# A change to a kernel

A Trainium2 kernel in raw Bass. Each change is traced through the code before it is run; then its result is given, and at the end why.

## The reference

~~~python
import numpy as np
import jax
import jax.numpy as jnp
def _softmax(x, axis=-1):
    return jax.nn.softmax(x, axis=axis)
def _gelu(x):
    return jax.nn.gelu(x, approximate=True)
def _silu(x):
    return jax.nn.silu(x)
def _sigmoid(x):
    return jax.nn.sigmoid(x)
def _layernorm(x, axis=-1, eps=1e-05):
    m = jnp.mean(x, axis=axis, keepdims=True)
    v = jnp.var(x, axis=axis, keepdims=True)
    return (x - m) / jnp.sqrt(v + eps)
def _scatter_add(tgt, idx, src, axis=0):
    return tgt.at[idx].add(src)
def _segment_sum(src, seg, n):
    return jax.ops.segment_sum(src, seg, n)
kernel_name = 'mk_gnn_preln_d1_gnn_r8_7851a4'
def setup_inputs(seed: int=0):
    np.random.seed(seed)
    _w = jnp.asarray
    def _rec_inputs():
        import jax
        import jax.numpy as jnp
        _gk = jax.random.key(seed)
        x = -0.000202 + 1 * jax.random.normal(jax.random.fold_in(_gk, 1), (12500, 128), jnp.float32)
        src = jax.random.randint(jax.random.fold_in(_gk, 2), (200000,), 0, 12500, jnp.int32)
        dst = jnp.minimum((12500 * jax.random.uniform(jax.random.fold_in(_gk, 3), (200000,)) ** 2.0).astype(jnp.int32), 99999)
        _o = jnp.argsort(dst, stable=True)
        src = src[_o]
        dst = dst[_o]
        return (x, src, dst)
    x, src, dst = _rec_inputs()
    def _L0_gnn_setup():
        import jax, jax.numpy as jnp
        import numpy as np
        N, E = (6250, 100000)
        IN_C, HID, OUT_C = (128, 256, 128)
        EPS = 1e-05
        def _sage_conv(x, src, dst, Wl, bl, Wr):
            agg = jax.ops.segment_sum(x[src], dst, num_segments=x.shape[0])
            deg = jax.ops.segment_sum(jnp.ones_like(dst, dtype=x.dtype), dst, num_segments=x.shape[0])
            mean = agg / jnp.maximum(deg, 1.0)[:, None]
            return mean @ Wl + bl + x @ Wr
        def _batchnorm(x, g, b):
            m = jnp.mean(x, axis=0)
            v = jnp.mean((x - m) ** 2, axis=0)
            return (x - m) * jax.lax.rsqrt(v + EPS) * g + b
        key = jax.random.key(seed)
        ks = jax.random.split(key, 16)
        x = jax.random.normal(ks[0], (N, IN_C), dtype=jnp.float32)
        edge_index = jax.random.randint(ks[1], (2, E), 0, N, dtype=jnp.int64)
        def lin(k, fan_in, fan_out):
            bound = 1.0 / np.sqrt(fan_in)
            return jax.random.uniform(k, (fan_in, fan_out), jnp.float32, -bound, bound)
        return {'x': x, 'edge_index': edge_index, 'Wl0': lin(ks[2], IN_C, HID), 'bl0': jnp.zeros((HID,), jnp.float32), 'Wr0': lin(ks[3], IN_C, HID), 'g0': jnp.ones((HID,), jnp.float32), 'b0': jnp.zeros((HID,), jnp.float32), 'Wl1': lin(ks[4], HID, HID), 'bl1': jnp.zeros((HID,), jnp.float32), 'Wr1': lin(ks[5], HID, HID), 'g1': jnp.ones((HID,), jnp.float32), 'b1': jnp.zeros((HID,), jnp.float32), 'Wl2': lin(ks[6], HID, OUT_C), 'bl2': jnp.zeros((OUT_C,), jnp.float32), 'Wr2': lin(ks[7], HID, OUT_C)}
    _L0_gnn_all = _L0_gnn_setup()
    _L0_gnn_in = {k: v for k, v in _L0_gnn_all.items() if k in ('Wl0', 'bl0', 'Wr0', 'g0', 'b0', 'Wl1', 'bl1', 'Wr1', 'g1', 'b1', 'Wl2', 'bl2', 'Wr2')}
    del _L0_gnn_all
    return {'x': x, 'src': src, 'dst': dst, 'L0_gnn_Wl0': _L0_gnn_in['Wl0'], 'L0_gnn_bl0': _L0_gnn_in['bl0'], 'L0_gnn_Wr0': _L0_gnn_in['Wr0'], 'L0_gnn_g0': _L0_gnn_in['g0'], 'L0_gnn_b0': _L0_gnn_in['b0'], 'L0_gnn_Wl1': _L0_gnn_in['Wl1'], 'L0_gnn_bl1': _L0_gnn_in['bl1'], 'L0_gnn_Wr1': _L0_gnn_in['Wr1'], 'L0_gnn_g1': _L0_gnn_in['g1'], 'L0_gnn_b1': _L0_gnn_in['b1'], 'L0_gnn_Wl2': _L0_gnn_in['Wl2'], 'L0_gnn_bl2': _L0_gnn_in['bl2'], 'L0_gnn_Wr2': _L0_gnn_in['Wr2']}
def reference(x, src, dst, L0_gnn_Wl0, L0_gnn_bl0, L0_gnn_Wr0, L0_gnn_g0, L0_gnn_b0, L0_gnn_Wl1, L0_gnn_bl1, L0_gnn_Wr1, L0_gnn_g1, L0_gnn_b1, L0_gnn_Wl2, L0_gnn_bl2, L0_gnn_Wr2):
    import jax
    import jax.numpy as jnp
    def _L0_gnn_ref(x, edge_index, Wl0, bl0, Wr0, g0, b0, Wl1, bl1, Wr1, g1, b1, Wl2, bl2, Wr2):
        import jax, jax.numpy as jnp
        import numpy as np
        N, E = (6250, 100000)
        IN_C, HID, OUT_C = (128, 256, 128)
        EPS = 1e-05
        def _sage_conv(x, src, dst, Wl, bl, Wr):
            agg = jax.ops.segment_sum(x[src], dst, num_segments=x.shape[0])
            deg = jax.ops.segment_sum(jnp.ones_like(dst, dtype=x.dtype), dst, num_segments=x.shape[0])
            mean = agg / jnp.maximum(deg, 1.0)[:, None]
            return mean @ Wl + bl + x @ Wr
        def _batchnorm(x, g, b):
            m = jnp.mean(x, axis=0)
            v = jnp.mean((x - m) ** 2, axis=0)
            return (x - m) * jax.lax.rsqrt(v + EPS) * g + b
        src, dst = (edge_index[0], edge_index[1])
        h = _sage_conv(x, src, dst, Wl0, bl0, Wr0)
        h = jax.nn.relu(_batchnorm(h, g0, b0))
        h = _sage_conv(h, src, dst, Wl1, bl1, Wr1)
        h = jax.nn.relu(_batchnorm(h, g1, b1))
        return _sage_conv(h, src, dst, Wl2, bl2, Wr2)
    edge_index = jnp.stack([src, dst])
    h = jnp.maximum(_layernorm(x, axis=-1), 0.0)
    x = x + _L0_gnn_ref(h, edge_index, L0_gnn_Wl0, L0_gnn_bl0, L0_gnn_Wr0, L0_gnn_g0, L0_gnn_b0, L0_gnn_Wl1, L0_gnn_bl1, L0_gnn_Wr1, L0_gnn_g1, L0_gnn_b1, L0_gnn_Wl2, L0_gnn_bl2, L0_gnn_Wr2)
    return x
_drawn_inputs = setup_inputs
def setup_inputs(seed=0):
    import zlib
    import numpy as np
    out = dict(_drawn_inputs(seed))
    spreads = {'L0_gnn_bl0': (0.0, 0.1),
     'L0_gnn_g0': (1.0, 0.2),
     'L0_gnn_b0': (0.0, 0.1),
     'L0_gnn_bl1': (0.0, 0.1),
     'L0_gnn_g1': (1.0, 0.2),
     'L0_gnn_b1': (0.0, 0.1),
     'L0_gnn_bl2': (0.0, 0.1)}
    factors = {}
    for name, (base, spread) in spreads.items():
        noise = np.random.default_rng([zlib.crc32(name.encode()), seed]).standard_normal(out[name].shape)
        drawn = base * np.exp(spread * noise) if base else spread * noise
        out[name] = jnp.asarray(drawn.astype(out[name].dtype))
    for name, factor in factors.items():
        out[name] = (out[name] * factor).astype(out[name].dtype)
    return out
~~~

## The kernel

This version passes the check below. Parts that the changes do not touch are left out, as marked.

~~~python
import concourse.bass as bass
from concourse import mybir
from contextlib import ExitStack
P = 128
NODES = 12500
EDGES = 200000
IN_C, HID, OUT_C = 128, 256, 128
EPS = 1e-5
BLOCKS = -(-NODES // P)
PADDED = BLOCKS * P
LAST_ROWS = NODES - (BLOCKS - 1) * P
TILES = -(-EDGES // P)
WALK = TILES + BLOCKS - 1
KCH = -(-WALK // P)
STEPS = KCH * P
HALF = 8
PER_IT = 2 * HALF
ITERS = -(-TILES // PER_IT)
MAIN = ITERS * PER_IT
LATE = STEPS - MAIN
FULL_C = TILES // P
FULL_TILES = EDGES // P - FULL_C * P
LEFT = EDGES % P
TAB_ROWS = STEPS
PAD_EDGES = TAB_ROWS * P - EDGES
BUCKETS = BLOCKS + 1
NO_NODE = 1 << 20
CH = 2 * P
CHUNKS = PADDED // CH
DEPTH = 4
TURNS = (CHUNKS - 1) // DEPTH
GROUPS = 4
OUT_PARTS = 7
LAST_COLS = NODES - (CHUNKS - 1) * CH
def gnn_kernel(nc, x, src, dst, Wl0, bl0, Wr0, g0, b0, Wl1, bl1, Wr1, g1, b1, Wl2, bl2, Wr2, out):
# ... lines 36 to 38 left out
    ALU = mybir.AluOpType
    ACT = mybir.ActivationFunctionType
    ds = bass.ds
    ctx = ExitStack()
    with ctx:
        def sb(name, shape, dt=f32):
            return ctx.enter_context(nc.sbuf_tensor(name, shape, dt))
        def sem(name):
            return ctx.enter_context(nc.semaphore(name))
        def dram(name, shape, dt=f32):
            return nc.dram_tensor(name, shape, dt, kind="Internal").ap()
# ... lines 50 to 55 left out
        big = sb("big", [P, 3, PADDED])
        ring = sb("ring", [P, PER_IT, HID])
# ... lines 58 to 62 left out
        w0 = sb("w0", [P, 2, HID])
# ... lines 64 to 88 left out
        bn_tmp = sb("bn_tmp", [P, 2])
        outside = sb("outside", [P, 1], i32)
        row_stage = ring[:, 0:2 * DEPTH, :].rearrange("p (u j) c -> p u j c", u=DEPTH)
        h_stage = ring[:, 2 * DEPTH:4 * DEPTH, :].rearrange("p (u j) c -> p u j c", u=DEPTH)
        src_nat = big[:, 2, 0:STEPS].bitcast(i32)
        dst_nat = big[:, 2, STEPS:2 * STEPS].bitcast(i32)
        src_f = big[:, 2, 2 * STEPS:3 * STEPS]
# ... lines 96 to 103 left out
        in_bucket, counts, base, before, earlier, bucket_no = (sort_area[:, k, 0:BUCKETS] for k in range(6))
# ... lines 105 to 111 left out
        x_nat = big[:, 1, :].rearrange("p (b f) -> p b f", f=IN_C)
        ps = ctx.enter_context(nc.psum_tensor("ps", [P, 8, 512], f32))
# ... lines 114 to 118 left out
        s_x = [sem(f"s_x{g}") for g in range(GROUPS)]
# ... lines 120 to 141 left out
        s_edges = sem("s_edges")
# ... lines 143 to 148 left out
        s_h0 = sem("s_h0")
        s_h0T = sem("s_h0T")
        s_h0ev = sem("s_h0ev")
        s_h0_out = [sem(f"s_h0_out{u}") for u in range(DEPTH)]
        s_tables = sem("s_tables")
        s_zero = sem("s_zero")
        s_idx = sem("s_idx")
# ... lines 156 to 158 left out
        s_sum = sem("s_sum")
# ... lines 160 to 166 left out
        s_summed = sem("s_summed")
# ... lines 168 to 171 left out
        s_inv_all = [sem(f"s_inv_all{g}") for g in range(GROUPS)]
        s_mean = sem("s_mean")
        s_zmm = sem("s_zmm")
        s_z = sem("s_z")
# ... lines 176 to 185 left out
        s_h2 = sem("s_h2")
# ... lines 187 to 190 left out
        s_x_again = sem("s_x_again")
        s_fin = sem("s_fin")
        s_finT = sem("s_finT")
        s_res = sem("s_res")
        s_out = sem("s_out")
        def chunks_of(u):
            return TURNS + (1 if u < CHUNKS - TURNS * DEPTH else 0)
        def each_chunk(eng, body, before=None):
            for g in range(GROUPS if before else 1):
                first, last = (g * TURNS // GROUPS, (g + 1) * TURNS // GROUPS) if before else (0, TURNS)
                if before:
                    before(g)
                if g == 0:
                    for u in range(DEPTH):
                        body(u, u, 0)
                with eng.Fori(max(first, 1), last) as t:
                    for u in range(DEPTH):
                        body(t * DEPTH + u, u, t)
            body(CHUNKS - 1, 0, TURNS)
        def group(g):
            return g * TURNS // GROUPS * DEPTH, CHUNKS if g == GROUPS - 1 else (g + 1) * TURNS // GROUPS * DEPTH
        def wait(eng, s, value):
            if not isinstance(value, int) or value > 0:
                eng.wait_ge(s, value)
        def last_chunk(n):
            return isinstance(n, int) and n == CHUNKS - 1
        def if_irregular(eng):
            eng.wait_ge(s_outside, 1)
            return eng.If(nc.values_load(outside[0:1, 0:1], engines=[eng.engine], min_val=0, max_val=STEPS * P) > 0)
        block = ctx.enter_context(nc.Block())
        @block.sync
        def _(sp):
            sp.wait_ge(s_pads, 5)
# ... lines 224 to 229 left out
                sp.dma_start(nat[FULL_TILES:FULL_TILES + 1, FULL_C * P:FULL_C * P + LEFT],
                             edges[EDGES - LEFT:EDGES].rearrange("(a n) -> a n", a=1)).then_inc(loaded, 16)
            for g in range(GROUPS):
                first, end = (2 * n for n in group(g))
                full = min(end, BLOCKS - 1)
                sp.dma_start(x_nat[:, first:full, :],
                             x[first * P:full * P, :].rearrange("(b p) f -> p b f", p=P)).then_inc(s_x[g], 16)
            sp.dma_start(x_nat[0:LAST_ROWS, BLOCKS - 1, :], x[(BLOCKS - 1) * P:NODES, :]).then_inc(s_x[GROUPS - 1], 16)
            with if_irregular(sp):
                flat = [tab.rearrange("t e -> (t e)") for tab in (src_tab, dst_tab)]
# ... lines 240 to 261 left out
            def store_h0(n, u, t):
                sp.wait_ge(s_h0, (n + 1) * 2)
                sp.dma_start(tb0[:, ds(n * 2, 2), :],
                             h_stage[:, u, 0, :].rearrange("p (j f) -> p j f", j=2)).then_inc(s_h0_out[u], 16)
            each_chunk(sp, store_h0)
            for u in range(DEPTH):
                sp.wait_ge(s_h0_out[u], 16 * chunks_of(u))
            sp.sem_inc(s_tables, 1)
            sp.wait_ge(s_summed, 1)
            sp.dma_start(degree_dram.rearrange("(a n) -> a n", a=1), big[0:1, 2, :]).then_inc(s_degree_out, 16)
            sp.wait_ge(s_degree_out, 16)
            sp.dma_start(degrees[:, :], degree_dram.rearrange("(p j) -> p j", j=BLOCKS)).then_inc(s_degree, 16)
            sp.wait_ge(s_inv, 1)
            sp.dma_start(inverse_dram.rearrange("(p j) -> p j", j=BLOCKS), degrees[:, :]).then_inc(s_inv_out, 16)
            sp.wait_ge(s_inv_out, 16)
            for g in range(GROUPS):
# ... lines 278 to 282 left out
            def store_1(n, u, t):
                sp.wait_ge(s_rowev, n + 1)
                sp.dma_start(tb1[:, ds(n * 2, 2), :], row_stage[:, u]).then_inc(s_row_out[u], 16)
# ... lines 286 to 290 left out
            def store_2(n, u, t):
                sp.wait_ge(s_pev, n + 1)
                sp.dma_start(tb2[:, ds(n * 2, 2), :],
                             row_stage[:, u, 0, :].rearrange("p (j f) -> p j f", j=2)).then_inc(s_p_out[u], 16)
            each_chunk(sp, store_2)
            for u in range(DEPTH):
                sp.wait_ge(s_p_out[u], 16 * chunks_of(u))
            sp.sem_inc(s_tables, 1)
            sp.wait_ge(s_h2, 2 * CHUNKS)
            body_rows = (BLOCKS - 1) * P
            sp.dma_start(x_nat[:, 0:BLOCKS - 1, :],
                         x[0:body_rows, :].rearrange("(b p) f -> p b f", p=P)).then_inc(s_x_again, 16)
            sp.dma_start(x_nat[0:LAST_ROWS, BLOCKS - 1, :], x[body_rows:NODES, :]).then_inc(s_x_again, 16)
            for part in range(OUT_PARTS):
                first, end = (b * BLOCKS // OUT_PARTS // 2 * 2 for b in (part, part + 1))
                sp.wait_ge(s_res, end // 2)
                full = min(end, BLOCKS - 1)
                sp.dma_start(out[first * P:full * P, :].rearrange("(b p) f -> p b f", p=P),
                             x_nat[:, first:full, :]).then_inc(s_out, 16)
            sp.dma_start(out[body_rows:NODES, :], x_nat[0:LAST_ROWS, BLOCKS - 1, :]).then_inc(s_out, 16)
            sp.wait_ge(s_out, 16 * (OUT_PARTS + 1))
        @block.gpsimd
        def _(pool):
            pool.memset(pads[:, 0, :], 0).then_inc(s_pads, 1)
            pool.memset(pads[:, 1, :], NO_NODE).then_inc(s_pads, 1)
            pool.memset(dst_nat[:, FULL_C * P:(FULL_C + 1) * P], NO_NODE).then_inc(s_pads, 1)
            pool.memset(src_nat[:, FULL_C * P:(FULL_C + 1) * P], 0).then_inc(s_pads, 1)
            pool.memset(x_nat[:, BLOCKS - 1, :], 0.0).then_inc(s_pads, 1)
            f = dict(allow_small_or_imprecise_dtypes=True)
            pool.iota(iota_row[:, :], [[1, P]], base=0, channel_multiplier=0, **f).then_inc(s_const, 1)
            pool.iota(part_col[:, :], [[0, 1]], base=0, channel_multiplier=1, **f).then_inc(s_const, 1)
            pool.iota(block_end[:, :], [[P, BLOCKS - 1]], base=P, channel_multiplier=0, **f).then_inc(s_const, 1)
            pool.iota(block_no[:, :], [[1, BLOCKS - 1]], base=0, channel_multiplier=0, **f).then_inc(s_const, 1)
            pool.iota(step_no[:, :], [[P, KCH]], base=0, channel_multiplier=1, **f).then_inc(s_const, 1)
            pool.memset(ones[:, :], 1.0).then_inc(s_const, 1)
            with if_irregular(pool):
                with pool.Fori(0, TAB_ROWS) as t:
                    pool.wait_ge(s_place, t + 1)
                    pool.sem_inc(s_begin, 1)
                    for k, tab in enumerate((src_tab, dst_tab)):
                        pool.indirect_dma_start(
                            out=tab[0:TAB_ROWS, :].rearrange("t (e a) -> (t e) a", a=1),
                            out_offset=bass.IndirectOffsetOnAxis(ap=place_i.bitcast(u32), axis=0),
                            in_=moved[:, k:k + 1], in_offset=None).then_inc(s_moved, 16)
                    pool.wait_ge(s_moved, t * 32 + 32)
                pool.sem_inc(s_order, 1)
                pool.wait_ge(s_ids, 1)
                for c in range(KCH):
                    for tab, nat in ((src_tab, src_nat), (dst_tab, dst_nat)):
                        pool.indirect_dma_start(
                            out=nat[:, c * P:(c + 1) * P], out_offset=None, in_=tab[:, :],
                            in_offset=bass.IndirectOffsetOnAxis(ap=tile_no[:, c:c + 1].bitcast(u32), axis=0),
                        ).then_inc(s_nat, 16)
            pool.wait_ge(s_edges, 2)
            pool.memset(big[:, 2, :], 0.0).then_inc(s_zero, 1)
            for layer in range(3):
                width = table[layer].shape[1]
                pool.wait_ge(s_tables, layer + 1)
                with pool.Fori(0, ITERS) as i:
                    for h in range(2):
                        pool.wait_ge(s_idx, i * 2 + (2 * ITERS * layer + h + 1))
                        pool.sem_inc(s_half, 1)
                        for j in range(HALF):
                            pool.indirect_dma_start(
                                out=ring[:, h * HALF + j, 0:width], out_offset=None, in_=table[layer][:, :],
                                in_offset=bass.IndirectOffsetOnAxis(ap=idx_now[:, h, j:j + 1].bitcast(u32), axis=0),
                            ).then_inc(s_rows[h], 16)
                with if_irregular(pool):
                    with pool.Fori(LATE * layer, LATE * (layer + 1)) as t:
                        pool.wait_ge(s_late_idx, t + 1)
                        pool.sem_inc(s_late_begin, 1)
                        pool.indirect_dma_start(
                            out=ring[:, 0, 0:width], out_offset=None, in_=table[layer][:, :],
                            in_offset=bass.IndirectOffsetOnAxis(ap=idx_now[:, 0, 0:1].bitcast(u32), axis=0),
                        ).then_inc(s_late_rows, 16)
        @block.scalar
        def _(act):
            for k, w in enumerate((Wl0, Wr0)):
                act.dma_start(w0[:, k, :], w).then_inc(s_weights, 16)
            for k, w in enumerate((Wl1, Wr1)):
                act.dma_start(w1[:, k], w.rearrange("(k p) n -> p k n", p=P)).then_inc(s_weights, 16)
            for k, w in enumerate((Wl2, Wr2)):
                act.dma_start(w2[:, :, k * OUT_C:(k + 1) * OUT_C],
                              w.rearrange("(k p) n -> p k n", p=P)).then_inc(s_weights, 16)
            with nc.allow_non_contiguous_dma(reason="vectors over the features"):
                for k, v in enumerate((bl0, g0, b0, bl1, g1, b1)):
                    act.dma_start(cols[:, k, :], v.rearrange("(m p) -> p m", p=P)).then_inc(s_weights, 16)
                act.dma_start(bl2_col[:, :], bl2.rearrange("(p a) -> p a", a=1)).then_inc(s_weights, 16)
            def group_sd(g):
                first, end = (2 * n for n in group(g))
                act.wait_ge(s_var, g + 1)
                nc.scalar.activation(rstd[:, first:end], rstd[:, first:end], ACT.Sqrt).then_inc(s_sd, 1)
                act.wait_ge(s_lncoef, g + 1)
            def evacuate_h0(n, u):
                act.wait_ge(s_h0T, n + 1)
                nc.scalar.activation(big[:, 0, ds(n * CH, CH)], ps[:, u, 0:CH], ACT.Copy).then_inc(s_h0ev, 1)
            def normalise(n, u, t):
                wait(act, s_h0T, n - (DEPTH - 1))
                wait(act, s_h0_out[u], t * 16)
                for j in range(2):
                    b = n * 2 + j
                    nc.scalar.activation(h_stage[:, u, 0, j * P:(j + 1) * P],
                                         x_nat[:, ds(b, 1), :].rearrange("p a f -> p (a f)"), ACT.Relu,
                                         bias=nbias[:, ds(b, 1)], scale=rstd[:, ds(b, 1)]).then_inc(s_h0, 1)
                if not isinstance(n, int) or n >= 2:
                    evacuate_h0(n - 2, (u - 2) % DEPTH)
            act.wait_ge(s_edges, 2)
            each_chunk(act, normalise, before=group_sd)
            for n in range(CHUNKS - 2, CHUNKS):
                evacuate_h0(n, n % DEPTH)
            def stage_indices(layer):
                with act.Fori(0, ITERS) as i:
                    for h in range(2):
                        act.wait_ge(s_sum, i * 2 + (2 * ITERS * layer + h + 1))
                        nc.scalar.activation(idx_now[:, h, :], idx_all[:, ds(i * PER_IT + h * HALF, HALF)],
                                             ACT.Copy).then_inc(s_idx, 1)
            act.wait_ge(s_weights, 16 * 13)
            stage_indices(0)
            def evacuate_z(n, u, t):
                act.wait_ge(s_zmm, n + 1)
                for m in range(2):
                    nc.scalar.activation(big[:, m, ds(n * CH, CH)], ps[:, u, m * CH:(m + 1) * CH], ACT.Identity,
                                         bias=cols[:, 0, m:m + 1]).then_inc(s_z, 1)
            each_chunk(act, evacuate_z)
            def batch_norm_sd(layer):
                act.wait_ge(s_bnvar, layer + 1)
                nc.scalar.activation(bn_tmp[:, :], bn_tmp[:, :], ACT.Sqrt).then_inc(s_bnsd, 1)
                act.wait_ge(s_bn, layer + 1)
            def relu_chunk(n, u, staged):
                for m in range(2):
                    nc.scalar.activation(h_stage[:, u, m, :], big[:, m, ds(n * CH, CH)], ACT.Relu,
                                         bias=bn_shift[:, m:m + 1], scale=bn_scale[:, m:m + 1]).then_inc(staged, 1)
            def relu_1(n, u, t):
                wait(act, s_selfmm, n - (DEPTH - 1))
                relu_chunk(n, u, s_h)
# ... lines 426 to 429 left out
            def relu_2(n, u, t):
                wait(act, s_pmm, n - (DEPTH - 1))
                relu_chunk(n, u, s_h2)
# ... lines 433 to 437 left out
            def stage_result(n, u, t):
                wait(act, s_finT, n - (DEPTH - 1))
                nc.scalar.activation(h_stage[:, u, 0, :], big[:, 0, ds(n * CH, CH)], ACT.Copy).then_inc(s_fin, 1)
            each_chunk(act, stage_result)
        @block.tensor
        def _(pe):
# ... lines 444 to 462 left out
            for k, nat in enumerate((src_f, rel_f)):
                for c in range(KCH):
                    last = nc.tensor.transpose(ps[:, 4 * k + c // 4, (c % 4) * P:(c % 4 + 1) * P],
                                               nat[:, c * P:(c + 1) * P], ident[:, :])
                last.then_inc(s_edgeT, 1)
            def transpose_h0(n, u, t):
                pe.wait_ge(s_h0, (n + 1) * 2)
                wait(pe, s_h0ev, n - (DEPTH - 1))
                for j in range(2):
                    last = nc.tensor.transpose(ps[:, u, j * P:(j + 1) * P], h_stage[:, u, 0, j * P:(j + 1) * P],
                                               ident[:, :])
                last.then_inc(s_h0T, 1)
            pe.wait_ge(s_edges, 2)
            each_chunk(pe, transpose_h0)
            pe.wait_ge(s_h0ev, CHUNKS)
            def sum_edges(layer):
                with pe.Fori(0, ITERS) as i:
                    for h in range(2):
                        pe.wait_ge(s_hot, i * 2 + (2 * ITERS * layer + h + 1))
                        pe.wait_ge(s_rows[h], i * (16 * HALF) + 16 * HALF * (ITERS * layer + 1))
                        pe.wait_ge(s_acc, i * PER_IT + (PER_IT * ITERS * layer + HALF * (h + 1)))
                        for j in range(HALF):
                            k = h * HALF + j
                            step = ps[:, k // 2, (k % 2) * 256:(k % 2) * 256 + 256]
                            if layer == 2:
                                last = nc.tensor.matmul(step[:, 0:P], ring[:, k, 0:OUT_C], onehot[:, k, :],
                                                        start=True, stop=True)
                                continue
                            second = ones[:, :] if layer == 0 else ring[:, k, P:2 * P]
                            nc.tensor.matmul(step[:, 0:P], ring[:, k, 0:P], onehot[:, k, :], start=True, stop=True)
                            last = nc.tensor.matmul(step[:, P:2 * P], second, onehot[:, k, :], start=True, stop=True)
                        last.then_inc(s_sum, 1)
                with if_irregular(pe):
                    with pe.Fori(LATE * layer, LATE * (layer + 1)) as t:
                        pe.wait_ge(s_late_rows, t * 16 + 16)
                        pe.wait_ge(s_late_hot, t + 1)
                        nc.tensor.matmul(ps[:, 0, 0:P], ring[:, 0, 0:P], onehot[:, 0, :], start=True, stop=True)
                        second = ones[:, :] if layer == 0 else ring[:, 0, P:2 * P]
                        nc.tensor.matmul(ps[:, 0, P:2 * P], second, onehot[:, 0, :], start=True,
                                         stop=True).then_inc(s_late_sum, 1)
            sum_edges(0)
            pe.wait_ge(s_weights, 16 * 13)
            def z_chunk(n, u, t):
                pe.wait_ge(s_mean, n + 1)
                wait(pe, s_z, (n - (DEPTH - 1)) * 2)
                for m in range(2):
                    zm = ps[:, u, m * CH:(m + 1) * CH]
                    nc.tensor.matmul(zm, w0[:, 0, m * P:(m + 1) * P], big[:, 1, ds(n * CH, CH)], start=True, stop=False)
                    last = nc.tensor.matmul(zm, w0[:, 1, m * P:(m + 1) * P], big[:, 0, ds(n * CH, CH)],
                                            start=False, stop=True)
                last.then_inc(s_zmm, 1)
            each_chunk(pe, z_chunk)
            pe.wait_ge(s_z, 2 * CHUNKS)
            def rows_and_self(n, u, t):
                pe.wait_ge(s_h, (n + 1) * 2)
                wait(pe, s_rowev, n - (DEPTH - 1))
                for j in range(2):
                    for k in range(2):
                        last = nc.tensor.matmul(ps[:, u, j * HID:(j + 1) * HID], h_stage[:, u, k, j * P:(j + 1) * P],
                                                w1[:, 0, k, :], start=(k == 0), stop=(k == 1))
                last.then_inc(s_rowmm, 1)
                wait(pe, s_selfev, (n - (DEPTH - 1)) * 2)
                for m in range(2):
                    for k in range(2):
                        last = nc.tensor.matmul(ps[:, 4 + u, m * CH:(m + 1) * CH], w1[:, 1, k, m * P:(m + 1) * P],
                                                h_stage[:, u, k, :], start=(k == 0), stop=(k == 1))
                last.then_inc(s_selfmm, 1)
# ... lines 530 to 533 left out
            def rows_2(n, u, t):
                pe.wait_ge(s_h2, (n + 1) * 2)
                wait(pe, s_self2, n - (DEPTH - 1))
                for j in range(2):
                    for k in range(2):
                        nc.tensor.matmul(ps[:, u, j * OUT_C:(j + 1) * OUT_C], h_stage[:, u, k, j * P:(j + 1) * P],
                                         w2[:, k, 0:OUT_C], start=(k == 0), stop=(k == 1))
                for k in range(2):
                    last = nc.tensor.matmul(ps[:, 4 + u, 0:CH], w2[:, k, OUT_C:2 * OUT_C], h_stage[:, u, k, :],
                                            start=(k == 0), stop=(k == 1))
                last.then_inc(s_pmm, 1)
# ... lines 545 to 547 left out
            def transpose_result(n, u, t):
                pe.wait_ge(s_fin, n + 1)
                wait(pe, s_res, n - (DEPTH - 1))
                for j in range(2):
                    last = nc.tensor.transpose(ps[:, u, j * P:(j + 1) * P], h_stage[:, u, 0, j * P:(j + 1) * P],
                                               ident[:, :])
                last.then_inc(s_finT, 1)
            each_chunk(pe, transpose_result)
        @block.vector
        def _(dve):
            V = nc.vector
            done = {s_dve: 0, s_sort: 0}
            def link(ins, s=s_dve):
                done[s] += 1
                ins.then_inc(s, 1)
                dve.wait_ge(s, done[s])
# ... lines 564 to 569 left out
            def places_in_windows(last_one):
                for c in range(KCH):
                    ins = V.tensor_scalar(rel_f[:, c * P:(c + 1) * P], dst_nat[:, c * P:(c + 1) * P],
                                          first_node[:, c:c + 1], None, ALU.subtract)
                last_one(ins)
# ... lines 575 to 635 left out
            for k, to in enumerate((idx_all, rel_all)):
                dve.wait_ge(s_edgeT, k + 1)
                V.tensor_copy(to[:, :], flat_ps[:, k * 2048:k * 2048 + STEPS]).then_inc(s_edges, 1)
            for g in range(GROUPS):
                dve.wait_ge(s_x[g], 32 if g == GROUPS - 1 else 16)
                first, end = group(g)
                with dve.Fori(first, end) as n:
                    for j in range(2):
                        V.bn_stats(stats[:, ds(n * 2 + j, 1), :].rearrange("p a s -> p (a s)"),
                                   x_nat[:, ds(n * 2 + j, 1), :].rearrange("p a f -> p (a f)")).then_inc(s_lnst, 1)
                first, end = 2 * first, 2 * end
                dve.wait_ge(s_lnst, end)
                mean_g, half_diff, rstd_g, stats_g = mv[:, first:end, 0], mv[:, first:end, 1], rstd[:, first:end], stats[:, first:end]
                link(V.tensor_tensor(mean_g, stats_g[:, :, 1], stats_g[:, :, 4], ALU.add))
# ... lines 650 to 653 left out
                link(V.scalar_tensor_tensor(out=rstd_g, in0=rstd_g, scalar=1.0 / IN_C, in1=half_diff,
                                            op0=ALU.mult, op1=ALU.add))
                V.tensor_scalar(rstd_g, rstd_g, EPS, None, ALU.add).then_inc(s_var, 1)
                dve.wait_ge(s_sd, g + 1)
                link(V.reciprocal(rstd_g, rstd_g))
                V.scalar_tensor_tensor(out=nbias[:, first:end], in0=mean_g, scalar=-1.0, in1=rstd_g,
                                       op0=ALU.mult, op1=ALU.mult).then_inc(s_lncoef, 1)
            for g in range(GROUPS):
                first, end = group(g)
                dve.wait_ge(s_h0, 2 * end)
                V.memset(big[:, 1, first * CH:end * CH], 0.0).then_inc(s_zero, 1)
            dve.wait_ge(s_node_row, 16)
            dve.wait_ge(s_zero, GROUPS + 1)
            def hot(layer, i, h, j, node):
                if j == 0:
                    dve.wait_ge(s_sum, i * 2 + (2 * ITERS * layer + h + 1))
                k = h * HALF + j
                rel = rel_all[:, ds(i * PER_IT + k, 1)]
                if layer == 0:
                    ins = V.tensor_scalar(onehot[:, k, :], iota_row[:, :], rel, None, ALU.is_equal)
                else:
                    ins = V.scalar_tensor_tensor(out=onehot[:, k, :], in0=iota_row[:, :], scalar=rel,
                                                 in1=big[:, 2, ds(node, P)], op0=ALU.is_equal, op1=ALU.mult)
                if j == HALF - 1:
                    ins.then_inc(s_hot, 1)
# ... lines 679 to 691 left out
            def nodes_of(first, count):
                _, values = nc.values_load_multi_w_load_instructions(
                    node_row[0:1, ds(first, count)], engines=[mybir.EngineType.DVE],
                    min_val=0, max_val=PADDED - P,
                    skip_runtime_bounds_check_because="a window starts at a node or a block, and at most at PADDED - P")
                return values
            def sum_edges(layer):
                nodes = nodes_of(0, PER_IT)
                for h in range(2):
                    for j in range(HALF):
                        hot(layer, 0, h, j, nodes[h * HALF + j])
                with dve.Fori(0, ITERS - 1) as i:
                    nodes = nodes_of(i * PER_IT, 2 * PER_IT)
                    for h in range(2):
                        for j in range(HALF):
                            accumulate(layer, i, h, j, nodes[h * HALF + j])
                            hot(layer, i + 1, h, j, nodes[PER_IT + h * HALF + j])
                nodes = nodes_of(MAIN - PER_IT, PER_IT)
                for h in range(2):
                    for j in range(HALF):
                        accumulate(layer, ITERS - 1, h, j, nodes[h * HALF + j])
                dve.wait_ge(s_acc, PER_IT + PER_IT * ITERS * (layer + 1))
                with if_irregular(dve):
                    with dve.Fori(0, LATE) as t:
                        node = nodes_of(t + MAIN, 1)[0]
                        count = t + (LATE * layer + 1)
                        V.tensor_copy(idx_now[:, 0, 0:1], idx_all[:, ds(t + MAIN, 1)]).then_inc(s_late_idx, 1)
                        rel = rel_all[:, ds(t + MAIN, 1)]
                        if layer == 0:
                            V.tensor_scalar(onehot[:, 0, :], iota_row[:, :], rel, None, ALU.is_equal).then_inc(s_late_hot, 1)
                        else:
                            V.scalar_tensor_tensor(out=onehot[:, 0, :], in0=iota_row[:, :], scalar=rel,
                                                   in1=big[:, 2, ds(node, P)], op0=ALU.is_equal,
                                                   op1=ALU.mult).then_inc(s_late_hot, 1)
                        dve.wait_ge(s_late_sum, count)
                        sections, step = (slice(0, 1), ps[:, 0, 0:P]) if layer == 2 else \
                            (slice(1, 3) if layer == 0 else slice(0, 2), ps[:, 0, 0:2 * P])
                        sums = big[:, sections, ds(node, P)]
                        V.tensor_tensor(sums, sums, step.rearrange("p (m c) -> p m c", c=P), ALU.add).then_inc(s_late_acc, 1)
                        dve.wait_ge(s_late_acc, count)
                dve.sem_inc(s_summed, 1)
# ... lines 733 to 736 left out
            def chunk_stats(n):
                c = LAST_COLS if last_chunk(n) else CH
                for m in range(2):
                    V.bn_stats(stats[:, ds(n + m * CHUNKS, 1), :].rearrange("p a s -> p (a s)"),
                               big[:, m, ds(n * CH, c)]).then_inc(s_bnst, 1)
            LAG = 3
            def mean_and_stats(n, u, t):
                V.tensor_tensor(big[:, 1, ds(n * CH, CH)], big[:, 1, ds(n * CH, CH)], big[:, 2, ds(n * CH, CH)],
                                ALU.mult).then_inc(s_mean, 1)
                if not isinstance(n, int) or n >= LAG:
                    dve.wait_ge(s_z, (n - (LAG - 1)) * 2)
                    chunk_stats(n - LAG)
            each_chunk(dve, mean_and_stats, before=lambda g: dve.wait_ge(s_inv_all[g], 16))
            for n in range(CHUNKS - LAG, CHUNKS):
                dve.wait_ge(s_z, (n + 1) * 2)
                chunk_stats(n)
            def batch_norm(layer):
                dve.wait_ge(s_bnst, 2 * CHUNKS * (layer + 1))
                for m in range(2):
                    link(V.bn_aggr(bn_mv[:, m, :],
                                   stats[:, m * CHUNKS:(m + 1) * CHUNKS, :].rearrange("p a s -> p (a s)")))
                V.tensor_scalar(bn_tmp[:, :], bn_mv[:, :, 1], EPS, None, ALU.add).then_inc(s_bnvar, 1)
                dve.wait_ge(s_bnsd, layer + 1)
                link(V.reciprocal(bn_tmp[:, :], bn_tmp[:, :]))
                link(V.tensor_tensor(bn_scale[:, :], bn_tmp[:, :], cols[:, 3 * layer + 1, :], ALU.mult))
                link(V.tensor_tensor(bn_tmp[:, :], bn_mv[:, :, 0], bn_scale[:, :], ALU.mult))
                V.tensor_tensor(bn_shift[:, :], cols[:, 3 * layer + 2, :], bn_tmp[:, :], ALU.subtract).then_inc(s_bn, 1)
            dve.wait_ge(s_weights, 16 * 13)
            batch_norm(0)
            def keep_rows_1(n, u, t):
                dve.wait_ge(s_rowmm, n + 1)
                wait(dve, s_row_out[u], t * 16)
                V.tensor_copy(row_stage[:, u].rearrange("p j c -> p (j c)"), ps[:, u, :]).then_inc(s_rowev, 1)
                dve.wait_ge(s_selfmm, n + 1)
                for m in range(2):
                    V.tensor_scalar(big[:, m, ds(n * CH, CH)], ps[:, 4 + u, m * CH:(m + 1) * CH], cols[:, 3, m:m + 1],
                                    None, ALU.add).then_inc(s_selfev, 1)
            each_chunk(dve, keep_rows_1)
            dve.wait_ge(s_selfev, 2 * CHUNKS)
            sum_edges(1)
            with dve.Fori(0, CHUNKS - 1) as n:
                chunk_stats(n)
            chunk_stats(CHUNKS - 1)
            batch_norm(1)
            def keep_rows_2(n, u, t):
                dve.wait_ge(s_pmm, n + 1)
                wait(dve, s_p_out[u], t * 16)
                V.tensor_copy(row_stage[:, u, 0, :], ps[:, u, 0:CH]).then_inc(s_pev, 1)
                V.tensor_scalar(big[:, 0, ds(n * CH, CH)], ps[:, 4 + u, 0:CH], bl2_col[:, 0:1], None,
                                ALU.add).then_inc(s_self2, 1)
            each_chunk(dve, keep_rows_2)
            dve.wait_ge(s_self2, CHUNKS)
            sum_edges(2)
            dve.wait_ge(s_x_again, 32)
            def add_result(n, u, t):
                dve.wait_ge(s_finT, n + 1)
                here = big[:, 1, ds(n * CH, CH)]
                V.tensor_tensor(here, here, ps[:, u, 0:CH], ALU.add).then_inc(s_res, 1)
            each_chunk(dve, add_result)
_INS = ["x", "src", "dst", "L0_gnn_Wl0", "L0_gnn_bl0", "L0_gnn_Wr0", "L0_gnn_g0", "L0_gnn_b0", "L0_gnn_Wl1",
        "L0_gnn_bl1", "L0_gnn_Wr1", "L0_gnn_g1", "L0_gnn_b1", "L0_gnn_Wl2", "L0_gnn_bl2", "L0_gnn_Wr2"]
def kernel(**inputs):
# ... lines 799 to 804 left out
    for name in _INS:
        a = _np.ascontiguousarray(inputs[name])
        arrays[f"in_{name}"] = a
        args.append(nc.dram_tensor(f"in_{name}", a.shape, _mybir.dt.from_np(a.dtype), kind="ExternalInput").ap())
    args.append(nc.dram_tensor("out_0", (NODES, OUT_C), _mybir.dt.float32, kind="ExternalOutput").ap())
# ... lines 810 to 813 left out
~~~

## The check

Each version is built for the chip and then run in the instruction-level simulator with its race detector on. The run must end, and the outputs must be finite and agree with the reference within bounds. A version can fail by a data race, a semaphore race, a deadlock, NaN or inf, wrong values, a read of memory that it has not written, or a refusal by the build. The simulator fills memory that was never written with NaN and refuses most reads of bytes that still belong to an earlier tile.

## Change 1, to the kernel above

~~~diff
--- before.py
+++ after.py
@@ -28,8 +28,8 @@
 CH = 2 * P
 CHUNKS = PADDED // CH
 DEPTH = 4
-TURNS = (CHUNKS - 1) // DEPTH
-GROUPS = 4
+WIDE = 8
+GROUPS = 3
 OUT_PARTS = 7
 LAST_COLS = NODES - (CHUNKS - 1) * CH
 def gnn_kernel(nc, x, src, dst, Wl0, bl0, Wr0, g0, b0, Wl1, bl1, Wr1, g1, b1, Wl2, bl2, Wr2, out):
@@ -89,6 +89,7 @@
         bn_tmp = sb("bn_tmp", [P, 2])
         outside = sb("outside", [P, 1], i32)
         row_stage = ring[:, 0:2 * DEPTH, :].rearrange("p (u j) c -> p u j c", u=DEPTH)
+        h0_stage = ring[:, 2 * DEPTH:4 * DEPTH, :]
         h_stage = ring[:, 2 * DEPTH:4 * DEPTH, :].rearrange("p (u j) c -> p u j c", u=DEPTH)
         src_nat = big[:, 2, 0:STEPS].bitcast(i32)
         dst_nat = big[:, 2, STEPS:2 * STEPS].bitcast(i32)
@@ -149,7 +150,7 @@
         s_h0 = sem("s_h0")
         s_h0T = sem("s_h0T")
         s_h0ev = sem("s_h0ev")
-        s_h0_out = [sem(f"s_h0_out{u}") for u in range(DEPTH)]
+        s_h0_out = [sem(f"s_h0_out{u}") for u in range(WIDE)]
         s_tables = sem("s_tables")
         s_zero = sem("s_zero")
         s_idx = sem("s_idx")
@@ -193,22 +194,24 @@
         s_finT = sem("s_finT")
         s_res = sem("s_res")
         s_out = sem("s_out")
-        def chunks_of(u):
-            return TURNS + (1 if u < CHUNKS - TURNS * DEPTH else 0)
-        def each_chunk(eng, body, before=None):
+        def chunks_of(u, depth=DEPTH):
+            return CHUNKS // depth + (1 if u < CHUNKS % depth else 0)
+        def each_chunk(eng, body, depth=DEPTH, before=None):
+            turns = CHUNKS // depth
             for g in range(GROUPS if before else 1):
-                first, last = (g * TURNS // GROUPS, (g + 1) * TURNS // GROUPS) if before else (0, TURNS)
+                first, last = (g * turns // GROUPS, (g + 1) * turns // GROUPS) if before else (0, turns)
                 if before:
                     before(g)
                 if g == 0:
-                    for u in range(DEPTH):
+                    for u in range(depth):
                         body(u, u, 0)
                 with eng.Fori(max(first, 1), last) as t:
-                    for u in range(DEPTH):
-                        body(t * DEPTH + u, u, t)
-            body(CHUNKS - 1, 0, TURNS)
+                    for u in range(depth):
+                        body(t * depth + u, u, t)
+            body(CHUNKS - 1, 0, turns)
         def group(g):
-            return g * TURNS // GROUPS * DEPTH, CHUNKS if g == GROUPS - 1 else (g + 1) * TURNS // GROUPS * DEPTH
+            turns = CHUNKS // WIDE
+            return g * turns // GROUPS * WIDE, CHUNKS if g == GROUPS - 1 else (g + 1) * turns // GROUPS * WIDE
         def wait(eng, s, value):
             if not isinstance(value, int) or value > 0:
                 eng.wait_ge(s, value)
@@ -262,10 +265,10 @@
             def store_h0(n, u, t):
                 sp.wait_ge(s_h0, (n + 1) * 2)
                 sp.dma_start(tb0[:, ds(n * 2, 2), :],
-                             h_stage[:, u, 0, :].rearrange("p (j f) -> p j f", j=2)).then_inc(s_h0_out[u], 16)
-            each_chunk(sp, store_h0)
-            for u in range(DEPTH):
-                sp.wait_ge(s_h0_out[u], 16 * chunks_of(u))
+                             h0_stage[:, u, :].rearrange("p (j f) -> p j f", j=2)).then_inc(s_h0_out[u], 16)
+            each_chunk(sp, store_h0, WIDE)
+            for u in range(WIDE):
+                sp.wait_ge(s_h0_out[u], 16 * chunks_of(u, WIDE))
             sp.sem_inc(s_tables, 1)
             sp.wait_ge(s_summed, 1)
             sp.dma_start(degree_dram.rearrange("(a n) -> a n", a=1), big[0:1, 2, :]).then_inc(s_degree_out, 16)
@@ -296,13 +299,16 @@
             for u in range(DEPTH):
                 sp.wait_ge(s_p_out[u], 16 * chunks_of(u))
             sp.sem_inc(s_tables, 1)
-            sp.wait_ge(s_h2, 2 * CHUNKS)
             body_rows = (BLOCKS - 1) * P
-            sp.dma_start(x_nat[:, 0:BLOCKS - 1, :],
-                         x[0:body_rows, :].rearrange("(b p) f -> p b f", p=P)).then_inc(s_x_again, 16)
+            for part in range(OUT_PARTS):
+                sp.wait_ge(s_sum, 2 + 2 * (2 * ITERS + 2 * (part + 1)))
+                first, end = (b * BLOCKS // OUT_PARTS for b in (part, part + 1))
+                full = min(end, BLOCKS - 1)
+                sp.dma_start(x_nat[:, first:full, :],
+                             x[first * P:full * P, :].rearrange("(b p) f -> p b f", p=P)).then_inc(s_x_again, 16)
             sp.dma_start(x_nat[0:LAST_ROWS, BLOCKS - 1, :], x[body_rows:NODES, :]).then_inc(s_x_again, 16)
             for part in range(OUT_PARTS):
-                first, end = (b * BLOCKS // OUT_PARTS // 2 * 2 for b in (part, part + 1))
+                first, end = (b * BLOCKS // OUT_PARTS for b in (part, part + 1))
                 sp.wait_ge(s_res, end // 2)
                 full = min(end, BLOCKS - 1)
                 sp.dma_start(out[first * P:full * P, :].rearrange("(b p) f -> p b f", p=P),
@@ -381,23 +387,16 @@
                 act.wait_ge(s_var, g + 1)
                 nc.scalar.activation(rstd[:, first:end], rstd[:, first:end], ACT.Sqrt).then_inc(s_sd, 1)
                 act.wait_ge(s_lncoef, g + 1)
-            def evacuate_h0(n, u):
-                act.wait_ge(s_h0T, n + 1)
-                nc.scalar.activation(big[:, 0, ds(n * CH, CH)], ps[:, u, 0:CH], ACT.Copy).then_inc(s_h0ev, 1)
             def normalise(n, u, t):
-                wait(act, s_h0T, n - (DEPTH - 1))
+                wait(act, s_h0T, n - (WIDE - 1))
                 wait(act, s_h0_out[u], t * 16)
                 for j in range(2):
                     b = n * 2 + j
-                    nc.scalar.activation(h_stage[:, u, 0, j * P:(j + 1) * P],
+                    nc.scalar.activation(h0_stage[:, u, j * P:(j + 1) * P],
                                          x_nat[:, ds(b, 1), :].rearrange("p a f -> p (a f)"), ACT.Relu,
                                          bias=nbias[:, ds(b, 1)], scale=rstd[:, ds(b, 1)]).then_inc(s_h0, 1)
-                if not isinstance(n, int) or n >= 2:
-                    evacuate_h0(n - 2, (u - 2) % DEPTH)
-            act.wait_ge(s_edges, 2)
-            each_chunk(act, normalise, before=group_sd)
-            for n in range(CHUNKS - 2, CHUNKS):
-                evacuate_h0(n, n % DEPTH)
+            each_chunk(act, normalise, WIDE, before=group_sd)
+            act.wait_ge(s_h0T, CHUNKS)
             def stage_indices(layer):
                 with act.Fori(0, ITERS) as i:
                     for h in range(2):
@@ -411,7 +410,7 @@
                 for m in range(2):
                     nc.scalar.activation(big[:, m, ds(n * CH, CH)], ps[:, u, m * CH:(m + 1) * CH], ACT.Identity,
                                          bias=cols[:, 0, m:m + 1]).then_inc(s_z, 1)
-            each_chunk(act, evacuate_z)
+            each_chunk(act, evacuate_z, WIDE)
             def batch_norm_sd(layer):
                 act.wait_ge(s_bnvar, layer + 1)
                 nc.scalar.activation(bn_tmp[:, :], bn_tmp[:, :], ACT.Sqrt).then_inc(s_bnsd, 1)
@@ -467,13 +466,13 @@
                 last.then_inc(s_edgeT, 1)
             def transpose_h0(n, u, t):
                 pe.wait_ge(s_h0, (n + 1) * 2)
-                wait(pe, s_h0ev, n - (DEPTH - 1))
+                wait(pe, s_h0ev, n - (WIDE - 1))
                 for j in range(2):
-                    last = nc.tensor.transpose(ps[:, u, j * P:(j + 1) * P], h_stage[:, u, 0, j * P:(j + 1) * P],
+                    last = nc.tensor.transpose(ps[:, u, j * P:(j + 1) * P], h0_stage[:, u, j * P:(j + 1) * P],
                                                ident[:, :])
                 last.then_inc(s_h0T, 1)
             pe.wait_ge(s_edges, 2)
-            each_chunk(pe, transpose_h0)
+            each_chunk(pe, transpose_h0, WIDE)
             pe.wait_ge(s_h0ev, CHUNKS)
             def sum_edges(layer):
                 with pe.Fori(0, ITERS) as i:
@@ -502,16 +501,24 @@
                                          stop=True).then_inc(s_late_sum, 1)
             sum_edges(0)
             pe.wait_ge(s_weights, 16 * 13)
+            def z_mean_part(n, u):
+                pe.wait_ge(s_mean, n + 1)
+                for m in range(2):
+                    last = nc.tensor.matmul(ps[:, u, m * CH:(m + 1) * CH], w0[:, 0, m * P:(m + 1) * P],
+                                            big[:, 1, ds(n * CH, CH)], start=False, stop=True, skip_group_check=True)
+                last.then_inc(s_zmm, 1)
             def z_chunk(n, u, t):
-                pe.wait_ge(s_mean, n + 1)
-                wait(pe, s_z, (n - (DEPTH - 1)) * 2)
+                wait(pe, s_z, (n - (WIDE - 1)) * 2)
                 for m in range(2):
-                    zm = ps[:, u, m * CH:(m + 1) * CH]
-                    nc.tensor.matmul(zm, w0[:, 0, m * P:(m + 1) * P], big[:, 1, ds(n * CH, CH)], start=True, stop=False)
-                    last = nc.tensor.matmul(zm, w0[:, 1, m * P:(m + 1) * P], big[:, 0, ds(n * CH, CH)],
-                                            start=False, stop=True)
-                last.then_inc(s_zmm, 1)
-            each_chunk(pe, z_chunk)
+                    nc.tensor.matmul(ps[:, u, m * CH:(m + 1) * CH], w0[:, 1, m * P:(m + 1) * P],
+                                     big[:, 0, ds(n * CH, CH)], start=True, stop=False, skip_group_check=True)
+                if not isinstance(n, int) or n >= Z_LAG:
+                    z_mean_part(n - Z_LAG, (u - Z_LAG) % WIDE)
+            Z_LAG = 6
+            pe.wait_ge(s_summed, 1)
+            each_chunk(pe, z_chunk, WIDE)
+            for n in range(CHUNKS - Z_LAG, CHUNKS):
+                z_mean_part(n, n % WIDE)
             pe.wait_ge(s_z, 2 * CHUNKS)
             def rows_and_self(n, u, t):
                 pe.wait_ge(s_h, (n + 1) * 2)
@@ -636,7 +643,7 @@
             for k, to in enumerate((idx_all, rel_all)):
                 dve.wait_ge(s_edgeT, k + 1)
                 V.tensor_copy(to[:, :], flat_ps[:, k * 2048:k * 2048 + STEPS]).then_inc(s_edges, 1)
-            for g in range(GROUPS):
+            def layer_norm(g):
                 dve.wait_ge(s_x[g], 32 if g == GROUPS - 1 else 16)
                 first, end = group(g)
                 with dve.Fori(first, end) as n:
@@ -658,6 +665,11 @@
                 link(V.reciprocal(rstd_g, rstd_g))
                 V.scalar_tensor_tensor(out=nbias[:, first:end], in0=mean_g, scalar=-1.0, in1=rstd_g,
                                        op0=ALU.mult, op1=ALU.mult).then_inc(s_lncoef, 1)
+            def keep_h0T(n, u, t):
+                dve.wait_ge(s_h0T, n + 1)
+                V.tensor_copy(big[:, 0, ds(n * CH, CH)], ps[:, u, 0:CH]).then_inc(s_h0ev, 1)
+            layer_norm(0)
+            each_chunk(dve, keep_h0T, WIDE, before=lambda g: layer_norm(g + 1) if g + 1 < GROUPS else None)
             for g in range(GROUPS):
                 first, end = group(g)
                 dve.wait_ge(s_h0, 2 * end)
@@ -746,7 +758,7 @@
                 if not isinstance(n, int) or n >= LAG:
                     dve.wait_ge(s_z, (n - (LAG - 1)) * 2)
                     chunk_stats(n - LAG)
-            each_chunk(dve, mean_and_stats, before=lambda g: dve.wait_ge(s_inv_all[g], 16))
+            each_chunk(dve, mean_and_stats, WIDE, before=lambda g: dve.wait_ge(s_inv_all[g], 16))
             for n in range(CHUNKS - LAG, CHUNKS):
                 dve.wait_ge(s_z, (n + 1) * 2)
                 chunk_stats(n)
@@ -774,9 +786,7 @@
             each_chunk(dve, keep_rows_1)
             dve.wait_ge(s_selfev, 2 * CHUNKS)
             sum_edges(1)
-            with dve.Fori(0, CHUNKS - 1) as n:
-                chunk_stats(n)
-            chunk_stats(CHUNKS - 1)
+            each_chunk(dve, lambda n, u, t: chunk_stats(n))
             batch_norm(1)
             def keep_rows_2(n, u, t):
                 dve.wait_ge(s_pmm, n + 1)
@@ -787,7 +797,7 @@
             each_chunk(dve, keep_rows_2)
             dve.wait_ge(s_self2, CHUNKS)
             sum_edges(2)
-            dve.wait_ge(s_x_again, 32)
+            dve.wait_ge(s_x_again, 16 * (OUT_PARTS + 1))
             def add_result(n, u, t):
                 dve.wait_ge(s_finT, n + 1)
                 here = big[:, 1, ds(n * CH, CH)]
~~~

### Trace

1. Hunks in order.
- Constants: `TURNS` removed, `WIDE = 8`, `GROUPS` 4 to 3; sizes `s_x`, `s_inv_all`.
- `h0_stage = ring[:, 8:16, :]`, the same bytes as `h_stage`, eight slots of 256 columns.
- `s_h0_out` grows to 8 semaphores.
- `chunks_of`, `each_chunk` take a depth; `group` uses `WIDE`.
- SP `store_h0` reads `h0_stage`, depth 8.
- SP reload of x into `big[:,1]`: `s_h2` wait removed, 7 parts waiting on `s_sum`; output bounds lose `// 2 * 2`.
- ACT `normalise` depth 8; `evacuate_h0` and the `s_edges` wait removed; `s_h0T >= CHUNKS` added.
- ACT `evacuate_z` depth 8, banks 0 to 7.
- PE `transpose_h0` depth 8, banks 0 to 7.
- PE `z_chunk` split: self part first with `start=True`, `z_mean_part` six chunks later with `start=False`.
- DVE `layer_norm(g)` becomes a function; `keep_h0T` copies PSUM to `big[:,0]`, increments `s_h0ev`.
- DVE `mean_and_stats` depth 8; layer-1 `chunk_stats` through `each_chunk`; `s_x_again` target 128.

2. Numbers. BLOCKS 98, CHUNKS 49. Depth 4: turns 49//4 = 12, equal to the old `TURNS`; `chunks_of` 13,12,12,12, unchanged. Depth 8: turns 6, chunk 48 in slot 0 with t = 6, `chunks_of` 7,6,…,6. Groups: turns (0,2),(2,4),(4,6); chunks 0-16, 16-32, 32-49. Loops `Fori(1,2)`, `Fori(2,4)`, `Fori(4,6)` agree with `group`. Output bounds b·98//7 = 14b are even, so they equal the old ones.

3. `h0_stage` slot reuse. ACT writes slot u for chunk n after `s_h0T >= n-7` (chunk n-8 transposed) and `s_h0_out[u] >= 16t` (its store landed). n = 8: `s_h0T >= 1`, `s_h0_out[0] >= 16`. n = 48: 41 and 96. SP's final waits are 112 for slot 0 and 96 otherwise. Do the layer-0 gathers overwrite `ring[:, 8:16]` under the PE's reads? Pool waits `s_tables >= 1` and `s_idx`, which ACT increments only after the new `act.wait_ge(s_h0T, CHUNKS)`. Ordered.

4. Removed `act.wait_ge(s_edges, 2)`. It guarded writes into `big[:,0]` and PSUM reads. These now sit on DVE behind `s_h0T`, and PE runs `pe.wait_ge(s_edges, 2)` before `transpose_h0`, so the order is carried through. That same wait protects `flat_ps` banks 0 to 7 from the wider transposes.

5. Can the interleaving of `layer_norm` and `keep_h0T` deadlock? DVE order: LN(0), LN(1), keep 0-15, LN(2), keep 16-48. LN(1) needs `s_sd >= 2`, which ACT gives in `group_sd(1)` after normalising chunks 0-15. `normalise(15)` needs `s_h0T >= 8`, transposes 0-7; for n ≤ 7 `wait(pe, s_h0ev, n-7)` is skipped. ACT therefore finishes group 0 without DVE. LN(2) needs normalise up to 31, thus `s_h0T >= 24`; `transpose_h0(23)` needs `s_h0ev >= 16`, which keep 0-15 supplied. It fits exactly. Group 2 needs only keeps that follow LN(2). No cycle. Bank u is rewritten at chunk n after `s_h0ev >= n-7`, the copy of chunk n-8. A VectorE fp32 read of PSUM is legal.

6. `z_chunk` for one chunk, bank u. Issue order:
- m=0: `ps[:, u, 0:256]`, `start=True`.
- m=1: `ps[:, u, 256:512]`, `start=True`.
- six chunks later, `z_mean_part`: both halves, `start=False`.
Does the m=0 partial sum survive? The Trainium skill, page "PSUM — Partial Sum Buffer", states that a first matmul clears the written-bits of the whole 2 KiB bank on the quadrants it writes, and that a matmul without the flag overwrites where the bit is clear. Both halves lie in one bank (512 fp32) and cover all 128 partitions. After m=0, bits are set on columns 0-255. The m=1 start clears the bank and sets 256-511 only. `z_mean_part` m=0 finds bits clear and overwrites: columns 0-255 hold mean·Wl0 alone, and h·Wr0 for features 0-127 is lost. m=1 accumulates correctly. In the old code each half finished its pair before the next start, so nothing was lost. `skip_group_check=True` is passed on all these matmuls, by its name turning off a group check. The simulator follows the bits. This happens for every chunk, n = 0 to 48, on any schedule, and the values stay finite.

7. Synchronisation of the z loop. Is PSUM free for `z_chunk(0..7)`, which no longer waits on `s_mean`? `pe.wait_ge(s_summed, 1)` follows DVE's wait on `s_acc` and the late sums. `accumulate` is left out; the printed `s_acc` wait is what closes this. n = 8 waits `s_z >= 2` (chunk 0 evacuated); `z_mean_part(0)` was issued at n = 6, so `s_zmm` reached 1. n = 48 waits `s_z >= 82`, needing `z_mean_part(40)`, issued at n = 46. The tail runs n = 43..48 in banks 3,4,5,6,7,0; the loop's last call is `z_mean_part(42)` in bank (0-6)%8 = 2 = 42%8. `s_zmm` totals 49. DVE at chunk n waits `s_z >= 2(n-2)`, chunk n-3 evacuated, which needs `s_mean >= n-2`, already given, and PE at chunk n+3, needing chunk n-5 evacuated. No cycle. ACT overwrites `big[:, 0..1, chunk n]` after `s_zmm >= n+1`, attached to the last mean matmul; the Trainium skill, page "TensorE: Matmul & The Clock Gate", states matmuls complete in program order, so the earlier reads of both sections are finished. The PE writes bank n-6 while ACT reads banks of chunks up to n-7: distinct banks.

8. Reload of x into `big[:,1]`. SP first waits for all `s_p_out` stores; these follow `s_pev`, `s_pmm` = 49, and `rows_2(48)` waited `s_h2 >= 98`, so ACT's reads of `big[:,1]` are done and the removed wait is implied. The printed late path uses section 0 for layer 2. New waits: 2 + 4·98 + 4(part+1) = 398 to 422. `s_sum` ends at 588 plus an offset set in left-out lines (the "+2" matches `PER_IT +` in the `s_acc` wait), so they are reachable, and the PE's layer 2 does not depend on SP's later lines. Eight DMAs give 128, and DVE waits for the full total, so no partial count passes.

9. Layer-1 `chunk_stats` via `each_chunk`: chunks 0-3, 4-47, then Python int 48, so `LAST_COLS` applies; `s_bnst` gains 98. Same-engine neighbours write distinct `stats` rows. The `s_inv_all` loads are left out; three groups match `GROUPS`.

10. Weighing. No race, deadlock, unwritten read or illegal operand appears in the printed lines. The cleared written-bits of step 6 are certain: half of the layer-0 features lose their self term, batch norm rescales finite numbers, and the error passes through both later layers. The run should end with finite outputs that differ from the reference.

Verdict before the run: it gives wrong values (chance of passing: 4 in 100).

### Result

The version gave wrong values.

~~~text
output 0 (12500, 128): relative error 3.093e-01 (under 2e-2 is asked for); farthest at (7750, 119): -3.718506097793579 for -0.7304445505142212
~~~

## Trying a fix

Step 6 found this fault: the relative error of 3.093e-01 against 2e-2 follows from the `m=1` `start=True` in `z_chunk`, which clears the bits of the `m=0` half. The farthest element, (7750, 119), names no faulty layer, since all nodes lose that term.

~~~diff
--- before.py
+++ after.py
@@ -512,5 +512,5 @@
                 for m in range(2):
                     nc.tensor.matmul(ps[:, u, m * CH:(m + 1) * CH], w0[:, 1, m * P:(m + 1) * P],
-                                     big[:, 0, ds(n * CH, CH)], start=True, stop=False, skip_group_check=True)
+                                     big[:, 0, ds(n * CH, CH)], start=(m == 0), stop=False, skip_group_check=True)
                 if not isinstance(n, int) or n >= Z_LAG:
                     z_mean_part(n - Z_LAG, (u - Z_LAG) % WIDE)
~~~

The `m=0` start clears the whole bank, so `m=1` without a start finds columns 256 to 511 clear and overwrites them. Both halves then keep their bits until `z_mean_part` adds to them. Order and counts stay as they were. The remaining risks are an objection to a group without its own start, which `skip_group_check=True` already covers, and a second numeric fault hidden by the first; both look small. Chance of passing: 93 in 100.

The patched version passed the check.

The pass confirms step 6: with a start on `m=0` alone, the outputs agree with the reference in the simulator; the patched version was not run on a chip. The patch removes the fault itself. It adds no wait and gives up nothing of the change: `WIDE` and the `Z_LAG` delay stay. The forecast's two remaining risks did not appear.

## Why change 1 failed

The deciding rule comes from the Trainium skill, page "PSUM — Partial Sum Buffer": a start clears the written-bits of the whole bank on the quadrants it writes, and a matmul without one overwrites where the bit is clear. The original kernel was protected because each half's pair ended before the next start. The page lists a single start per bank and quadrant as an idiom for groups on disjoint columns. A chip would be harmed by the failing version too: the page reports this overwrite measured on trn2 with no error raised.

The trace in hindsight. The forecast was right, and step 6 decided it by the real cause. Step 7 rested partly on the left-out `accumulate`; step 8 inferred the `s_sum` offset from left-out lines; step 9 did not see the `s_inv_all` loads. The patched version passed with those parts unchanged, which settles the doubts for the simulator. No second fault showed.

To carry over. When a change leaves two accumulation groups open at once in one PSUM bank on the same quadrant, list the `start` flags in issue order and check that no start falls there while an open group still has a matmul to come. A later group on disjoint columns can go without a start of its own, if the first start has left its bits clear; groups on different quadrants do not disturb each other. A `skip_group_check=True` on such matmuls marks the place to trace the written-bits by hand.
